# A change to a kernel

A Trainium2 kernel in Tile for eight cores. Each change is traced through the code before it is run; then its result is given, and at the end why.

## The inputs

From the reference program:

~~~python
kernel_name = 'mk_perceiver_d1_seqx_r4_1ae3d5'
~~~

The reference program's inputs, by name, type and shape, before any split over the cores:

~~~text
x: bfloat16 [2, 64, 256]
ctx_1024: bfloat16 [2, 1024, 256]
L0_xattn_Wq: bfloat16 [256, 1024]
L0_xattn_Wkv: bfloat16 [256, 2048]
L0_xattn_null_key: bfloat16 [64]
L0_xattn_null_value: bfloat16 [64]
L0_xattn_Wout: bfloat16 [1024, 256]
L0_xattn_bout: bfloat16 [256]
L0_attn_Wq: bfloat16 [256, 256]
L0_attn_Wk: bfloat16 [256, 256]
L0_attn_Wv: bfloat16 [256, 512]
L0_attn_Wg: bfloat16 [256, 512]
L0_attn_Wgk1: bfloat16 [256, 16]
L0_attn_Wgk2: bfloat16 [16, 256]
L0_attn_bgk2: bfloat16 [256]
L0_attn_Wo: bfloat16 [512, 256]
L0_attn_g_norm_weight: bfloat16 [128]
L0_ffn_wg: bfloat16 [256, 8]
L0_ffn_fc1_w: bfloat16 [8, 1024, 256]
L0_ffn_fc1_b: bfloat16 [8, 1024]
L0_ffn_fc2_w: bfloat16 [8, 1024, 256]
L0_ffn_fc2_b: bfloat16 [8, 256]
L0_ffn_ln_gamma: bfloat16 [256]
L0_ffn_ln_beta: bfloat16 [256]
~~~

## The kernel

This version passes the check below.

~~~python
import math
import ml_dtypes
import numpy as np
from concourse import bass, mybir
BF = mybir.dt.bfloat16
F32 = mybir.dt.float32
ACT = mybir.ActivationFunctionType
ALU = mybir.AluOpType
AX = mybir.AxisListType
STAGE = 0
HEAD4 = ("core_a", "core_b")
ALL8 = ("core_a", "core_b", "hbm")
def input_shard_spec():
    return {
        "ctx_1024": ("hbm", None, None),
        "L0_xattn_Wq": (None, HEAD4),
        "L0_attn_Wq": (None, HEAD4),
        "L0_attn_Wk": (None, HEAD4),
        "L0_attn_Wv": (None, HEAD4),
        "L0_attn_Wg": (None, HEAD4),
        "L0_attn_Wgk2": (None, HEAD4),
        "L0_attn_bgk2": (HEAD4,),
        "L0_ffn_fc1_w": (ALL8, None, None),
        "L0_ffn_fc1_b": (ALL8, None),
        "L0_ffn_fc2_w": (ALL8, None, None),
        "L0_ffn_fc2_b": (ALL8, None),
    }
def _constants():
    eye = np.eye(128)
    cols = {}
    parts = []
    pos = 0
    def add(name, a):
        nonlocal pos
        full = np.zeros((128, a.shape[1]))
        full[: a.shape[0]] = a
        cols[name] = (pos, pos + a.shape[1])
        parts.append(full)
        pos += a.shape[1]
    add("ident", eye)
    half = np.arange(128) // 64
    add("block", (half[:, None] == half[None, :]).astype(float))
    add("eye2", np.concatenate([np.eye(64), np.eye(64)], 0))
    t = np.arange(128)
    add("tri", (t[:, None] < t[None, :]).astype(float))
    t = np.arange(64)
    spans, masks = [], []
    for hs in (32, 16, 8, 4, 2, 1):
        mid = t // (2 * hs) * (2 * hs) + hs
        u, tt, mm = t[:, None], t[None, :], mid[None, :]
        left = (tt < mm) & (u > tt) & (u < mm)
        right = (tt >= mm) & (u >= mm) & (u <= tt)
        spans.append((left | right).astype(float))
        same = (t[:, None] // (2 * hs)) == (t[None, :] // (2 * hs))
        masks.append((same & (t[:, None] < mid[:, None]) & (t[None, :] >= mid[None, :])) * 0.125)
    add("spans", np.concatenate(spans, 1))
    diag = np.eye(64) * 0.0625
    add("masks", np.concatenate([np.concatenate(masks[:3] + [diag], 1), np.concatenate(masks[3:] + [diag], 1)], 0))
    add("iota8", np.tile(np.arange(8.0), (128, 1)))
    return np.concatenate(parts, 1).astype(ml_dtypes.bfloat16), cols
def kernel(tc, ins, outs):
    engines = {mybir.EngineType.PE, mybir.EngineType.Activation, mybir.EngineType.DVE}
    with tc.manual_schedule(engines=engines):
        _kernel(tc, {k: v[:] for k, v in ins.items()}, outs[0][:])
def _kernel(tc, ins, out):
    nc = tc.nc
    groups = [list(range(8))]
    PE, V, S, P, SP = nc.tensor, nc.vector, nc.scalar, nc.gpsimd, nc.sync
    const_np, ccols = _constants()
    const_d = nc.inline_tensor(const_np, name="consts")
    NCONST = const_np.shape[1]
    with tc.sbuf_pool(name="sb", bufs=1) as sb:
        def T(name, shape, dt=BF):
            return sb.tile(shape, dt, name=name)
        ctx = T("ctx", [128, 8, 256])
        x = T("x", [128, 256])
        idt = T("idt", [128, 128])
        cs1 = T("cs1", [128, 192])
        cst = T("cst", [128, NCONST - 320])
        wq = T("wq", [128, 2, 256])
        wk = T("wk", [128, 2, 256])
        wv = T("wv", [128, 2, 256])
        wout = T("wout", [128, 8, 256])
        nv = T("nv", [128, 128])
        nk = T("nk", [128, 1])
        aq = T("aq", [128, 2, 64])
        ak = T("ak", [128, 2, 64])
        av = T("av", [128, 2, 128])
        ag = T("ag", [128, 2, 128])
        gk1 = T("gk1", [128, 2, 16])
        gk2 = T("gk2", [16, 64])
        wo = T("wo", [128, 4, 256])
        gnw = T("gnw", [128, 1])
        f1 = T("f1", [128, 8, 256])
        f2 = T("f2", [128, 8, 256])
        wg = T("wg", [128, 2, 8])
        bout = T("bout", [1, 256])
        bgk = T("bgk", [1, 64])
        b1 = T("b1", [1, 1024])
        b2 = T("b2", [1, 256])
        gamma = T("gamma", [128, 256])
        beta = T("beta", [128, 256])
        pid_sp = nc.sync.partition_id()
        pid_v = nc.vector.partition_id()
        ctx_v = ins["ctx_1024"].rearrange("b (p c) d -> (b p) c d", p=128)
        chunk2 = lambda w: w.rearrange("(c p) n -> p c n", p=128)
        row = lambda a: a.rearrange("(o d) -> o d", o=1)
        col = lambda a: a.rearrange("(d o) -> d o", o=1)
        wkv = chunk2(ins["L0_xattn_Wkv"])
        off = (pid_sp // 2) * 256
        SP.dma_start(out=x[:], in_=ins["x"].rearrange("b t d -> (b t) d"))
        SP.dma_start(out=idt[:], in_=const_d[:, 0:128])
        SP.dma_start(out=ctx[:, 0:4], in_=ctx_v[:, 0:4])
        SP.dma_start(out=ctx[:, 4:8], in_=ctx_v[:, 4:8])
        SP.dma_start(out=wk[:], in_=wkv[:, :, bass.ds(off, 256)])
        SP.dma_start(out=wq[:], in_=chunk2(ins["L0_xattn_Wq"]))
        SP.dma_start(out=wv[:], in_=wkv[:, :, bass.ds(off + 1024, 256)])
        SP.dma_start(out=cs1[:], in_=const_d[:, 128:320])
        P.dma_start(out=nk[0:64], in_=col(ins["L0_xattn_null_key"]))
        P.dma_start(out=nk[64:128], in_=col(ins["L0_xattn_null_key"]))
        for j in range(2):
            P.dma_start(out=nv[:, 64 * j : 64 * j + 64], in_=row(ins["L0_xattn_null_value"]).to_broadcast((128, 64)))
        P.dma_start(out=gk1[:], in_=chunk2(ins["L0_attn_Wgk1"]))
        P.dma_start(out=gk2[:], in_=ins["L0_attn_Wgk2"])
        P.dma_start(out=bout[:], in_=row(ins["L0_xattn_bout"]))
        P.dma_start(out=bgk[:], in_=row(ins["L0_attn_bgk2"]))
        SP.dma_start(out=f1[:], in_=ins["L0_ffn_fc1_w"].rearrange("e (p c) d -> (e p) c d", p=128))
        SP.dma_start(out=wout[:], in_=chunk2(ins["L0_xattn_Wout"]))
        SP.dma_start(out=cst[:], in_=const_d[:, 320:])
        SP.dma_start(out=wg[:], in_=chunk2(ins["L0_ffn_wg"]))
        SP.dma_start(out=ak[:], in_=chunk2(ins["L0_attn_Wk"]))
        SP.dma_start(out=aq[:], in_=chunk2(ins["L0_attn_Wq"]))
        SP.dma_start(out=ag[:], in_=chunk2(ins["L0_attn_Wg"]))
        SP.dma_start(out=av[:], in_=chunk2(ins["L0_attn_Wv"]))
        SP.dma_start(out=gnw[:], in_=col(ins["L0_attn_g_norm_weight"]))
        SP.dma_start(out=wo[:], in_=chunk2(ins["L0_attn_Wo"]))
        SP.dma_start(out=b1[:], in_=ins["L0_ffn_fc1_b"])
        SP.dma_start(out=b2[:], in_=ins["L0_ffn_fc2_b"])
        SP.dma_start(out=f2[:], in_=ins["L0_ffn_fc2_w"].rearrange("e (p c) d -> (e p) c d", p=128))
        SP.dma_start(out=gamma[:], in_=row(ins["L0_ffn_ln_gamma"]).to_broadcast((128, 256)))
        SP.dma_start(out=beta[:], in_=row(ins["L0_ffn_ln_beta"]).to_broadcast((128, 256)))
        C = lambda n: cst[:, ccols[n][0] - 320 : ccols[n][1] - 320]
        ident = idt[:]
        tri = C("tri")
        block, eye2 = cs1[:, 0:128], cs1[:, 128:192]
        spans = C("spans")[0:64]
        masks = C("masks").rearrange("p (i t) -> p i t", i=4)
        iota8 = C("iota8")
        S.preload_act_table_set("abs_reciprocal_sqrt_and_small")
        warm = T("warm", [128, 512])
        V.memset(warm[:], 0.0)
        ones_t, nones_t, mean_t = T("ones_t", [128, 128]), T("nones_t", [128, 128]), T("mean_t", [128, 128])
        eps5 = T("eps5", [128, 1], F32)
        V.memset(eps5[:], 1e-5)
        V.memset(ones_t[:], 1.0)
        V.memset(nones_t[:], -1.0)
        V.memset(mean_t[:], 1.0 / 128)
        ones, nones, mean, ones1 = ones_t[:], nones_t[:], mean_t[:], ones_t[0:1]
        qbd = T("qbd", [128, 2, 128])
        V.memset(qbd[:], 0.0)
        def stats(src, name):
            st = T(name + "_st", [128, 6], F32)
            mv = T(name + "_mv", [128, 2], F32)
            V.bn_stats(out=st[:], in_=src)
            V.bn_aggr(out=mv[:], in_=st[:])
            return mv
        def act_rstd(mv, name):
            rs = T(name + "_rs", [128, 1], F32)
            S.activation(rs[:], mv[:, 1:2], ACT.Abs_reciprocal_sqrt, bias=eps5[:])
            return rs
        mine1 = [T(f"mine1{p}", [128, 64]) for p in range(2)]
        every1 = [T(f"every1{p}", [128, 8, 64]) for p in range(2)]
        mine2 = T("mine2", [128, 64])
        every2 = T("every2", [128, 8, 64])
        mine3 = [T(f"mine3{j}", [128, 128]) for j in range(2)]
        every3 = [T(f"every3{j}", [128, 8, 128]) for j in range(2)]
        with tc.psum_pool(name="p1", bufs=1) as p1:
            w1 = lambda name, shape, dt=F32: p1.tile(shape, dt, name=name, tag="w", bufs=3)
            s1 = lambda name, shape, dt=F32: p1.tile(shape, dt, name=name, tag="s", bufs=4)
            wu_cur = [p1.tile([128, 512], F32, name="wu")]
            def fill(n, cols=512):
                for i in range(n):
                    PE.matmul(wu_cur[0][:, 0:cols], warm[:, 0:128], warm[:, 0:cols], start=True, stop=True)
            fill(4)
            fill(1, 256)
            mv0 = stats(x[:], "ln0")
            rs0 = act_rstd(mv0, "ln0")
            S.preload_act_table_set("exp_and_others")
            nkt = T("nkt", [128, 1])
            S.activation(nkt[:], nk[:], ACT.Tanh)
            blockf = T("blockf", [128, 128], F32)
            P.tensor_copy(blockf[:], block)
            ctxT = T("ctxT", [128, 2, 8, 128])
            kT = T("kT", [128, 2, 1024])
            def ctx_tr(h):
                for d in range(2):
                    t_ps = s1("ctxT_ps", [128, 4, 128], BF)
                    for c in range(4):
                        PE.transpose(t_ps[:, c, :], ctx[:, 4 * h + c, 128 * d : 128 * d + 128], ident)
                    V.tensor_copy(ctxT[:, d, 4 * h : 4 * h + 4], t_ps[:])
            def k_proj(p, h):
                k_ps = w1("k_ps", [128, 512])
                for d in range(2):
                    PE.matmul(k_ps[:], wk[:, d, 128 * p : 128 * p + 128], ctxT[:, d, 4 * h : 4 * h + 4, :], start=d == 0, stop=d == 1)
                S.activation(kT[:, p, 512 * h : 512 * h + 512], k_ps[:], ACT.Tanh)
            selb = T("selb", [128, 64])
            V.tensor_copy(selb[:], idt[:, bass.ds((pid_v % 2) * 64, 64)])
            selr0 = T("selr0", [128, 64])
            selm0 = T("selm0", [128, 64])
            V.tensor_scalar(out=selr0[:], in0=selb[:], scalar1=rs0[:], scalar2=None, op0=ALU.mult)
            V.tensor_scalar(out=selm0[:], in0=selb[:], scalar1=mv0[:, 0:1], scalar2=rs0[:], op0=ALU.mult, op1=ALU.mult)
            ctx_tr(0)
            q_ps = w1("q_ps", [128, 512])
            for d in range(2):
                PE.matmul(q_ps[:, 64 * d : 64 * d + 64], x[:, 128 * d : 128 * d + 128], selr0[:], start=True, stop=False)
                PE.matmul(q_ps[:, 64 * d : 64 * d + 64], nones, selm0[:], start=False, stop=True)
            xnT0 = T("xnT0", [128, 2, 64])
            V.tensor_copy(xnT0[:].rearrange("p a t -> p (a t)"), q_ps[:, 0:128])
            ctx_tr(1)
            for p in range(2):
                for d in range(2):
                    PE.matmul(q_ps[:, 128 + 64 * p : 192 + 64 * p], wq[:, d, 128 * p : 128 * p + 128], xnT0[:, d, :], start=d == 0, stop=d == 1)
            for j in range(2):
                sl = slice(64 * j, 64 * j + 64)
                S.activation(qbd[sl, :, sl], q_ps[sl, 128:256].rearrange("p (a q) -> p a q", a=2), ACT.Tanh)
            k_proj(0, 0)
            k_proj(0, 1)
            k_proj(1, 0)
            mx = T("mx", [128, 2, 2], F32)
            nm = T("nm", [128, 2], F32)
            nb = T("nb", [128, 2], F32)
            ncol = T("ncol", [128, 2], F32)
            pexp = T("pexp", [128, 2, 8, 128])
            PT = T("PT", [128, 2, 8, 128])
            v_sb = T("v_sb", [128, 8, 128])
            cT = T("cT", [128, 2, 128])
            acc = T("acc", [128, 2, 2], F32)
            pn = T("pn", [128, 2], F32)
            rd = T("rd", [128, 2], F32)
            dg = T("dg", [128, 2, 64], F32)
            dgn = T("dgn", [128, 2, 128])
            rdr = T("rdr", [128, 2, 64], F32)
            s_ps = {}
            def score(p, h):
                t_ = s_ps[p, h] = s1("s_ps", [128, 512])
                PE.matmul(t_[:], qbd[:, p, :], kT[:, p, 512 * h : 512 * h + 512], start=True, stop=True)
                V.tensor_reduce(out=mx[:, p, h : h + 1], in_=t_[:], axis=AX.X, op=ALU.max)
            def row_max(p):
                V.tensor_scalar(out=nm[:, p : p + 1], in0=mx[:, p, 0:1], scalar1=mx[:, p, 1:2], scalar2=ncol[:, p : p + 1], op0=ALU.max, op1=ALU.max)
                V.tensor_scalar(out=nb[:, p : p + 1], in0=nm[:, p : p + 1], scalar1=-0.125, scalar2=None, op0=ALU.mult)
            def exp_half(p, h):
                S.activation(pexp[:, p, 4 * h : 4 * h + 4].rearrange("p c j -> p (c j)"), s_ps[p, h][:], ACT.Exp, scale=0.125, bias=nb[:, p : p + 1], accum_out=acc[:, p, h : h + 1])
            def v_proj(i):
                t_ = w1("v_ps", [128, 4, 128])
                for k in range(4):
                    for d in range(2):
                        PE.matmul(t_[:, k, :], ctxT[:, d, 4 * i + k, :], wv[:, d, 128:256], start=d == 0, stop=d == 1)
                S.copy(v_sb[:, 4 * i : 4 * i + 4], t_[:])
            def c_half(h, c_ps):
                for d in range(2):
                    for c in range(4 * h, 4 * h + 4):
                        PE.matmul(c_ps[:, d, :], ctx[:, c, 128 * d : 128 * d + 128], PT[:, 0, c, :], start=c + d == 0, stop=c == 7, skip_group_check=True)
            def p_tr(p, h):
                t_ = w1("pT_ps", [128, 4, 128], BF)
                for c in range(4):
                    PE.transpose(t_[:, c, :], pexp[:, p, 4 * h + c, :], ident)
                return t_
            def p_cp(p, h, t_):
                V.tensor_copy(PT[:, p, 4 * h : 4 * h + 4], t_[:])
            def p_tr_split(p, h):
                for k in range(2):
                    t_ = w1("pT_ps", [128, 2, 128], BF)
                    for c in range(2):
                        PE.transpose(t_[:, c, :], pexp[:, p, 4 * h + 2 * k + c, :], ident)
                    dst = PT[:, p, 4 * h + 2 * k : 4 * h + 2 * k + 2]
                    (S.copy if k else V.tensor_copy)(dst, t_[:])
            def null_exp(p):
                S.activation(pn[:, p : p + 1], ncol[:, p : p + 1], ACT.Exp, scale=0.125, bias=nb[:, p : p + 1])
                P.tensor_scalar(out=dgn[:, p], in0=ident, scalar1=pn[:, p : p + 1], scalar2=None, op0=ALU.mult)
            def den_sum(p):
                V.tensor_scalar(out=rd[:, p : p + 1], in0=acc[:, p, 0:1], scalar1=acc[:, p, 1:2], scalar2=pn[:, p : p + 1], op0=ALU.add, op1=ALU.add)
            def den_rec(p):
                V.reciprocal(rd[:, p : p + 1], rd[:, p : p + 1])
            def den_diag(p):
                V.tensor_scalar(out=dg[:, p], in0=eye2, scalar1=rd[:, p : p + 1], scalar2=None, op0=ALU.mult)
            def o_null(p, o_ps):
                PE.matmul(o_ps[:], nv[:], dgn[:, p], start=False, stop=True, skip_group_check=True)
            def o_half(h, o_ps):
                for c in range(4 * h, 4 * h + 4):
                    PE.matmul(o_ps[:], v_sb[:, c, :], PT[:, 1, c, :], start=c == 0, stop=False, skip_group_check=True)
            def r_rep(p):
                r_ps = s1("r_ps", [128, 64])
                PE.matmul(r_ps[:], blockf[:], dg[:, p], start=True, stop=True)
                S.copy(rdr[:, p], r_ps[:])
            def o_done(p, o_ps):
                for j in range(2):
                    sl = slice(64 * j, 64 * j + 64)
                    V.tensor_tensor(out=mine1[p][sl, :], in0=o_ps[sl, sl], in1=rdr[sl, p], op=ALU.mult)
            score(0, 0)
            k_proj(1, 1)
            n_ps = w1("n_ps", [128, 2])
            for p in range(2):
                PE.matmul(n_ps[:, p : p + 1], qbd[:, p, :], nkt[:], start=True, stop=True)
            S.copy(ncol[:], n_ps[:])
            score(0, 1)
            v_proj(0)
            score(1, 0)
            row_max(0)
            score(1, 1)
            v_proj(1)
            exp_half(0, 0)
            exp_half(0, 1)
            null_exp(0)
            row_max(1)
            exp_half(1, 0)
            exp_half(1, 1)
            null_exp(1)
            c_ps, o0_ps = s1("c_ps", [128, 2, 128]), s1("o_ps", [128, 128])
            o1_ps = w1("o_ps", [128, 128])
            p_cp(0, 0, p_tr(0, 0))
            p_cp(0, 1, p_tr(0, 1))
            den_sum(0)
            c_half(0, c_ps)
            den_rec(0)
            p_cp(1, 0, p_tr(1, 0))
            c_half(1, c_ps)
            S.copy(cT[:], c_ps[:])
            den_diag(0)
            den_sum(1)
            den_rec(1)
            p_tr_split(1, 1)
            den_diag(1)
            r_rep(0)
            o_half(0, o1_ps)
            for d in range(2):
                PE.matmul(o0_ps[:], wv[:, d, 0:128], cT[:, d, :], start=d == 0, stop=False, skip_group_check=True)
            o_null(0, o0_ps)
            r_rep(1)
            o_half(1, o1_ps)
            o_null(1, o1_ps)
            o_done(0, o0_ps)
            o_done(1, o1_ps)
            with tc.collective(replica_groups=groups, shared_outs=[every1[0][:], every1[1][:]], sems=2) as cc:
                inc = []
                for p in range(2):
                    inc.append(cc.remote_dma_broadcast_einops(every1[p][:], mine1[p][:], remote_sem=cc.sems[p], repeat="R p t -> S p R t"))
                for p in range(2):
                    cc.wait_inc(cc.sems[p], inc[p], acquire=[every1[p][:]])
            S.preload_act_table_set("abs_reciprocal_sqrt_and_small")
        with tc.psum_pool(name="p2", bufs=1, reuse_waits="tile") as p2:
            bank = lambda name, shape, dt=F32: p2.tile(shape, dt, name=name, tag="bank", bufs=6)
            wu_cur[0] = p2.tile([128, 512], F32, name="wu2")
            xacc = p2.tile([128, 256], F32, name="xacc", tag="xacc", bufs=1)
            PE.matmul(xacc[:], ident, x[:], start=True, stop=False, skip_group_check=True)
            PE.matmul(xacc[:], ones1, bout[:], start=False, stop=False, skip_group_check=True)
            g_ps = bank("g_ps", [16, 2, 128], BF)
            for d in range(2):
                PE.transpose(g_ps[:, d, :], gk1[:, d, :], ident)
            gk1T = T("gk1T", [16, 2, 128])
            V.tensor_copy(gk1T[:], g_ps[:])
            cs_ps = bank("cs_ps", [128, 8])
            for d in range(2):
                PE.matmul(cs_ps[:], ones, wg[:, d, :], start=d == 0, stop=d == 1)
            f1T = T("f1T", [128, 2, 8, 128])
            def f1_tr(d):
                t_ps = bank("f1T_ps", [128, 8, 128], BF)
                for c in range(8):
                    PE.transpose(t_ps[:, c, :], f1[:, c, 128 * d : 128 * d + 128], ident)
                return t_ps
            def f1_cp(d, t_ps):
                for i in range(2):
                    V.tensor_copy(f1T[:, d, 4 * i : 4 * i + 4], t_ps[:, 4 * i : 4 * i + 4])
            f1_cp(0, f1_tr(0))
            gw_ps = bank("gw_ps", [128, 2, 64])
            for d in range(2):
                PE.matmul(gw_ps[:, d, :], gk1T[:, d, :], gk2[:], start=True, stop=True)
            wgk = T("wgk", [128, 2, 64])
            V.tensor_copy(wgk[:], gw_ps[:])
            pidf = T("pidf", [128, 1], F32)
            V.tensor_copy(pidf[:], iota8[:, bass.ds(pid_v, 1)])
            cs = T("cs", [128, 8], F32)
            V.tensor_copy(cs[:], cs_ps[:])
            fill(1)
            for p in range(2):
                for g in range(4):
                    PE.matmul(xacc[:], every1[p][:, 2 * g : 2 * g + 2, :], wout[:, 2 * g + p, :], start=False, stop=p == 1 and g == 3, skip_group_check=True)
            if STAGE == 1:
                o_sb = T("o_sb", [128, 256])
                V.tensor_copy(o_sb[:], xacc[:])
                SP.dma_start(out=out.rearrange("b t d -> (b t) d"), in_=o_sb[:])
                return
            f1_ps = f1_tr(1)
            fill(3)
            mv1 = stats(xacc[:], "ln1")
            x1b = T("x1b", [128, 256])
            S.copy(x1b[:], xacc[:])
            rs1 = act_rstd(mv1, "ln1")
            S.preload_act_table_set("natural_log_exp_and_others")
            selr = T("selr", [128, 64])
            selm = T("selm", [128, 64])
            V.tensor_scalar(out=selr[:], in0=selb[:], scalar1=rs1[:], scalar2=None, op0=ALU.mult)
            V.tensor_scalar(out=selm[:], in0=selb[:], scalar1=mv1[:, 0:1], scalar2=rs1[:], op0=ALU.mult, op1=ALU.mult)
            xT_ps = bank("xT_ps", [128, 2, 64])
            for d in range(2):
                PE.matmul(xT_ps[:, d, :], x1b[:, 128 * d : 128 * d + 128], selr[:], start=True, stop=False)
                PE.matmul(xT_ps[:, d, :], nones, selm[:], start=False, stop=True)
            xnT1 = T("xnT1", [128, 2, 2, 64])
            V.tensor_copy(xnT1[:, :, 0, :], xT_ps[:])
            S.copy(xnT1[:, :, 1, :], xT_ps[:])
            f1_cp(1, f1_ps)
            fill(1)
            z_ps = bank("z_ps", [64, 64])
            PE.matmul(z_ps[:], ones1[:, 0:64], bgk[:], start=True, stop=False)
            for d in range(2):
                PE.matmul(z_ps[:], xnT1[:, d, 0, :], wgk[:, d, :], start=False, stop=d == 1)
            qk_ps = bank("qk_ps", [128, 2, 64])
            for i, w in enumerate((ak, aq)):
                for d in range(2):
                    for r in range(2):
                        PE.matmul(qk_ps[64 * r : 64 * r + 64, i, :], w[:, d, :], xnT1[:, d, 0, :], start=d == 0, stop=d == 1, skip_group_check=True)
            gt_ps = bank("gt_ps", [128, 64])
            for d in range(2):
                PE.matmul(gt_ps[:], ag[:, d, :], xnT1[:, d, 0, :], start=d == 0, stop=d == 1)
            v_ps = bank("v_ps", [128, 128])
            for d in range(2):
                PE.matmul(v_ps[:], xnT1[:, d], av[:, d, :], start=d == 0, stop=d == 1)
            za = T("za", [64, 64], F32)
            zm = T("zm", [64, 64])
            ez = T("ez", [64, 64], F32)
            lsp = T("lsp", [64, 64])
            S.activation(za[:], z_ps[:], ACT.Abs)
            V.tensor_scalar(out=zm[:], in0=z_ps[:], scalar1=0.0, scalar2=-1.0, op0=ALU.min, op1=ALU.mult)
            S.activation(ez[:], za[:], ACT.Exp, scale=-1.0)
            S.activation(lsp[:], ez[:], ACT.Ln, bias=1.0)
            d_ps = bank("d_ps", [128, 192])
            for i, w in enumerate((zm, lsp)):
                for r in range(2):
                    PE.matmul(d_ps[64 * r : 64 * r + 64, :], w[:], spans[:, 192 * r : 192 * r + 192], start=i == 0, stop=i == 1, skip_group_check=True)
            fill(3)
            KQ = T("KQ", [128, 2, 4, 64])
            KE, QE = KQ[:, 0], KQ[:, 1]
            V.tensor_copy(KQ[:, :, 3, :], qk_ps[:])
            ge = T("ge", [128, 64], F32)
            gg = T("gg", [128, 64], F32)
            gate = T("gate", [128, 64], F32)
            E = T("E", [128, 3, 64])
            S.activation(E[:].rearrange("p i t -> p (i t)"), d_ps[:], ACT.Exp, scale=-1.0 / 16.0)
            V.tensor_tensor(out=KQ[:, :, 0:3, :], in0=E[:].rearrange("p (a i) t -> p a i t", a=1).to_broadcast((128, 2, 3, 64)), in1=KQ[:, :, 3:4, :].to_broadcast((128, 2, 3, 64)), op=ALU.mult)
            vr = T("vr", [128, 128])
            S.copy(vr[:], v_ps[:])
            S.activation(ge[:], gt_ps[:], ACT.Exp, scale=-1.0)
            S.preload_act_table_set("abs_reciprocal_sqrt_and_small")
            a_ps = bank("a_ps", [128, 4, 64])
            for i in (3, 0, 1, 2):
                for r in range(2):
                    sl = slice(64 * r, 64 * r + 64)
                    PE.matmul(a_ps[sl, i, :], KE[sl, i, :], QE[sl, i, :], start=True, stop=True)
            fill(2)
            am = T("am", [128, 4, 64])
            V.tensor_tensor(out=am[:], in0=a_ps[:], in1=masks, op=ALU.mult)
            oT_ps = bank("oT_ps", [128, 64])
            for i in range(4):
                PE.matmul(oT_ps[:], vr[:], am[:, i, :], start=i == 0, stop=i == 3)
            V.tensor_scalar(out=gg[:], in0=gt_ps[:], scalar1=gnw[:], scalar2=None, op0=ALU.mult)
            V.tensor_scalar(out=ge[:], in0=ge[:], scalar1=1.0, scalar2=None, op0=ALU.add)
            V.reciprocal(ge[:], ge[:])
            V.tensor_tensor(out=gate[:], in0=gg[:], in1=ge[:], op=ALU.mult)
            fill(1, 256)
            sq = T("sq", [128, 64])
            S.activation(sq[:], oT_ps[:], ACT.Square)
            ms_ps = bank("ms_ps", [128, 64])
            PE.matmul(ms_ps[:], mean, sq[:], start=True, stop=True)
            og = T("og", [128, 64], F32)
            V.tensor_tensor(out=og[:], in0=oT_ps[:], in1=gate[:], op=ALU.mult)
            rms = T("rms", [128, 64], F32)
            S.activation(rms[:], ms_ps[:], ACT.Abs_reciprocal_sqrt, bias=eps5[:])
            V.tensor_tensor(out=mine2[:], in0=og[:], in1=rms[:], op=ALU.mult)
            with tc.collective(replica_groups=groups, shared_outs=[every2[:]], sems=1) as cc:
                (recv,) = cc.sems
                inc = cc.remote_dma_broadcast_einops(every2[:], mine2[:], remote_sem=recv, repeat="R p t -> S p R t")
                cc.wait_inc(recv, inc, acquire=[every2[:]])
            b1v = b1[:].rearrange("o (p c) -> o c p", c=8)
            h_ps = []
            for half in range(2):
                t_ = bank("h_ps", [128, 4, 128])
                h_ps.append(t_)
                for i in range(4):
                    PE.matmul(t_[:, i, :], b1v[:, 4 * half + i, :], ones1, start=i == 0, stop=False, skip_group_check=True)
            y_ps = []
            for j in range(2):
                t_ = bank("y_ps", [128, 128])
                y_ps.append(t_)
                PE.matmul(t_[:], ones1, b2[:, 128 * j : 128 * j + 128], start=True, stop=False, skip_group_check=True)
            fill(3)
            for c in range(4):
                PE.matmul(xacc[:], every2[:, 2 * c : 2 * c + 2, :], wo[:, c, :], start=False, stop=c == 3, skip_group_check=True)
            if STAGE == 2:
                o_sb = T("o_sb", [128, 256])
                V.tensor_copy(o_sb[:], xacc[:])
                SP.dma_start(out=out.rearrange("b t d -> (b t) d"), in_=o_sb[:])
                return
            mv2 = stats(xacc[:], "ln2")
            fill(3)
            x2h = T("x2h", [128, 256])
            S.copy(x2h[:], xacc[:])
            rs2 = act_rstd(mv2, "ln2")
            S.preload_act_table_set("silu_and_others")
            x2l = T("x2l", [128, 256])
            V.tensor_tensor(out=x2l[:], in0=xacc[:], in1=x2h[:], op=ALU.subtract)
            xr_ps = bank("xr_ps", [128, 2, 2, 128], BF)
            for i, src in enumerate((x2h, x2l)):
                for d in range(2):
                    PE.transpose(xr_ps[:, i, d, :], src[:, 128 * d : 128 * d + 128], ident)
            dr = T("dr", [128, 128])
            dm = T("dm", [128, 128])
            V.tensor_scalar(out=dr[:], in0=ident, scalar1=rs2[:], scalar2=None, op0=ALU.mult)
            V.tensor_scalar(out=dm[:], in0=ident, scalar1=mv2[:, 0:1], scalar2=rs2[:], op0=ALU.mult, op1=ALU.mult)
            nmr = T("nmr", [128, 1], F32)
            V.tensor_scalar(out=nmr[:], in0=mv2[:, 0:1], scalar1=rs2[:], scalar2=-1.0, op0=ALU.mult, op1=ALU.mult)
            xn_ps = bank("xn_ps", [128, 2, 128])
            for d in range(2):
                PE.matmul(xn_ps[:, d, :], x2h[:, 128 * d : 128 * d + 128], dr[:], start=True, stop=False)
                PE.matmul(xn_ps[:, d, :], nones, dm[:], start=False, stop=True)
            xrT = T("xrT", [128, 2, 2, 128])
            V.tensor_copy(xrT[:], xr_ps[:])
            lg_ps = bank("lg_ps", [128, 8])
            for i in range(2):
                for d in range(2):
                    PE.matmul(lg_ps[:], xrT[:, i, d, :], wg[:, d, :], start=i + d == 0, stop=i + d == 2)
            xnT2 = T("xnT2", [128, 2, 128])
            V.tensor_copy(xnT2[:], xn_ps[:])
            hs = T("hs", [128, 8, 128])
            def fc1(half):
                for i in range(4):
                    for d in range(2):
                        PE.matmul(h_ps[half][:, i, :], f1T[:, d, 4 * half + i, :], xnT2[:, d, :], start=False, stop=d == 1, skip_group_check=True)
            def silu(half):
                S.activation(hs[:, 4 * half : 4 * half + 4], h_ps[half][:], ACT.Silu)
            fc1(0)
            fc1(1)
            lg = T("lg", [128, 8], F32)
            V.scalar_tensor_tensor(out=lg[:], in0=cs[:], scalar=mv2[:, 0:1], in1=lg_ps[:], op0=ALU.mult, op1=ALU.subtract, reverse1=True)
            m8 = T("m8", [128, 8], F32)
            i8 = T("i8", [128, 8], mybir.dt.uint32)
            V.max(out=m8[:], in_=lg[:])
            hd = T("hd", [128, 8], F32)
            V.tensor_scalar(out=hd[:], in0=m8[:], scalar1=m8[:, 0:1], scalar2=rs2[:], op0=ALU.subtract, op1=ALU.mult)
            V.max_index(i8[:], m8[:], lg[:])
            th = T("th", [128, 8], F32)
            S.activation(th[:], hd[:], ACT.Tanh, scale=0.5)
            silu(0)
            silu(1)
            xn2 = T("xn2", [128, 256], F32)
            xhi = T("xhi", [128, 256])
            S.activation(xn2[:], xacc[:], ACT.Identity, scale=rs2[:], bias=nmr[:])
            S.copy(xhi[:], xn2[:])
            S.preload_act_table_set("abs_reciprocal_sqrt_and_small")
            mk = T("mk", [128, 2])
            V.tensor_scalar(out=mk[:], in0=i8[:, 0:2], scalar1=pidf[:], scalar2=None, op0=ALU.is_equal)
            loc_ps = bank("loc_ps", [128, 2])
            PE.matmul(loc_ps[:], tri, mk[:], start=True, stop=False, skip_group_check=True)
            PE.matmul(loc_ps[:, 1:2], ones, mk[:, 0:1], start=False, stop=True, skip_group_check=True)
            n8 = T("n8", [128, 8], F32)
            es = T("es", [128, 8], F32)
            Z = T("Z", [128, 1], F32)
            s2 = T("s2", [128, 1], F32)
            kp = T("kp", [128, 2], F32)
            wk_ = T("wk_", [128, 2], F32)
            wtok = T("wtok", [128, 1], F32)
            V.tensor_scalar(out=n8[:], in0=th[:], scalar1=-1.0, scalar2=1.0, op0=ALU.mult, op1=ALU.add)
            V.reciprocal(n8[:], n8[:])
            V.scalar_tensor_tensor(out=kp[:], in0=loc_ps[:], scalar=40.0, in1=mk[:], op0=ALU.is_lt, op1=ALU.mult)
            V.scalar_tensor_tensor(out=es[:], in0=th[:], scalar=1.0, in1=n8[:], op0=ALU.add, op1=ALU.mult)
            V.tensor_reduce(out=Z[:], in_=es[:], axis=AX.X, op=ALU.add)
            V.tensor_tensor(out=s2[:], in0=es[:, 0:1], in1=es[:, 1:2], op=ALU.add)
            V.tensor_tensor(out=wk_[:], in0=kp[:], in1=es[:, 0:2], op=ALU.mult)
            V.scalar_tensor_tensor(out=s2[:], in0=Z[:], scalar=1.1920929e-07, in1=s2[:], op0=ALU.mult, op1=ALU.max)
            V.tensor_tensor(out=wtok[:], in0=wk_[:, 0:1], in1=wk_[:, 1:2], op=ALU.add)
            V.reciprocal(s2[:], s2[:])
            for j in range(2):
                for c in range(8):
                    PE.matmul(y_ps[j][:], hs[:, c, :], f2[:, c, 128 * j : 128 * j + 128], start=False, stop=c == 7, skip_group_check=True)
                V.tensor_scalar(out=mine3[j][:], in0=y_ps[j][:], scalar1=wtok[:], scalar2=s2[:], op0=ALU.mult, op1=ALU.mult)
            with tc.collective(replica_groups=groups, shared_outs=[every3[0][:], every3[1][:]], sems=2) as cc:
                inc = []
                for j in range(2):
                    inc.append(cc.remote_dma_broadcast_einops(every3[j][:], mine3[j][:], remote_sem=cc.sems[j], repeat="R p d -> S p R d"))
                for j in range(2):
                    cc.wait_inc(cc.sems[j], inc[j], acquire=[every3[j][:]])
            xlo = T("xlo", [128, 256])
            V.tensor_tensor(out=xlo[:], in0=xn2[:], in1=xhi[:], op=ALU.subtract)
            xb = T("xb", [128, 256], F32)
            V.tensor_tensor(out=xb[:], in0=xacc[:], in1=beta[:], op=ALU.add)
            r_ps = bank("r_ps", [128, 256])
            PE.matmul(r_ps[:], ident, xhi[:], start=True, stop=False, skip_group_check=True)
            fill(2)
            PE.matmul(r_ps[:], ident, xlo[:], start=False, stop=False, skip_group_check=True)
            fill(1)
            for j in range(2):
                for r in range(8):
                    PE.matmul(r_ps[:, 128 * j : 128 * j + 128], ident, every3[j][:, r, :], start=False, stop=r == 7, skip_group_check=True)
            mv3 = stats(r_ps[:], "ln3")
            gd = T("gd", [128, 256], F32)
            V.scalar_tensor_tensor(out=gd[:], in0=r_ps[:], scalar=mv3[:, 0:1], in1=gamma[:], op0=ALU.subtract, op1=ALU.mult)
            rs3 = act_rstd(mv3, "ln3")
            fin = T("fin", [128, 256])
            V.scalar_tensor_tensor(out=fin[:], in0=gd[:], scalar=rs3[:], in1=xb[:], op0=ALU.mult, op1=ALU.add)
            SP.dma_start(out=out.rearrange("b t d -> (b t) d"), in_=fin[:])
~~~

## The check

Each version is built for the chip and then run in the instruction-level simulator with its race detector on. The run must end, and the outputs must be finite and agree with the reference within bounds. A version can fail by a data race, a semaphore race, a deadlock, NaN or inf, wrong values, a read of memory that it has not written, or a refusal by the build. The simulator fills memory that was never written with NaN and refuses most reads of bytes that still belong to an earlier tile. Tile gives a tile its slot at its first write; tiles of one tag take their slots in the order in which the code first writes them, while other ready work may be reordered; a deadlock over slots is found when the kernel is built.

## Change 1, to the kernel above

~~~diff
--- before.py
+++ after.py
@@ -164,6 +164,8 @@
             V.bn_stats(out=st[:], in_=src)
             V.bn_aggr(out=mv[:], in_=st[:])
             return mv
+        def bc(t_, n):
+            return t_[:].rearrange("p (a t) -> p a t", a=1).to_broadcast((128, 2, n))
         def act_rstd(mv, name):
             rs = T(name + "_rs", [128, 1], F32)
             S.activation(rs[:], mv[:, 1:2], ACT.Abs_reciprocal_sqrt, bias=eps5[:])
@@ -398,15 +400,16 @@
             S.preload_act_table_set("natural_log_exp_and_others")
             selr = T("selr", [128, 64])
             selm = T("selm", [128, 64])
+            V.tensor_scalar(out=selm[:], in0=selb[:], scalar1=mv1[:, 0:1], scalar2=None, op0=ALU.mult)
             V.tensor_scalar(out=selr[:], in0=selb[:], scalar1=rs1[:], scalar2=None, op0=ALU.mult)
-            V.tensor_scalar(out=selm[:], in0=selb[:], scalar1=mv1[:, 0:1], scalar2=rs1[:], op0=ALU.mult, op1=ALU.mult)
-            xT_ps = bank("xT_ps", [128, 2, 64])
-            for d in range(2):
-                PE.matmul(xT_ps[:, d, :], x1b[:, 128 * d : 128 * d + 128], selr[:], start=True, stop=False)
-                PE.matmul(xT_ps[:, d, :], nones, selm[:], start=False, stop=True)
+            xT_ps = bank("xT_ps", [128, 3, 64])
+            for d in range(2):
+                PE.matmul(xT_ps[:, d, :], x1b[:, 128 * d : 128 * d + 128], selb[:], start=d == 0, stop=False, skip_group_check=True)
+            PE.matmul(xT_ps[:, 0:2, :], nones, bc(selm, 64), start=False, stop=True, skip_group_check=True)
+            PE.matmul(xT_ps[:, 2, :], ones, selr[:], start=True, stop=True, skip_group_check=True)
             xnT1 = T("xnT1", [128, 2, 2, 64])
-            V.tensor_copy(xnT1[:, :, 0, :], xT_ps[:])
-            S.copy(xnT1[:, :, 1, :], xT_ps[:])
+            for i in range(2):
+                V.tensor_tensor(out=xnT1[:, :, i, :], in0=xT_ps[:, 0:2, :], in1=xT_ps[:, 2:3, :].to_broadcast((128, 2, 64)), op=ALU.mult)
             f1_cp(1, f1_ps)
             fill(1)
             z_ps = bank("z_ps", [64, 64])
@@ -444,11 +447,14 @@
             gg = T("gg", [128, 64], F32)
             gate = T("gate", [128, 64], F32)
             E = T("E", [128, 3, 64])
+            S.activation(ge[:], gt_ps[:], ACT.Exp, scale=-1.0)
+            S.activation(ge[:], ge[:], ACT.Ln, bias=1.0)
+            V.tensor_scalar(out=gg[:], in0=gt_ps[:], scalar1=gnw[:], scalar2=None, op0=ALU.mult)
             S.activation(E[:].rearrange("p i t -> p (i t)"), d_ps[:], ACT.Exp, scale=-1.0 / 16.0)
             V.tensor_tensor(out=KQ[:, :, 0:3, :], in0=E[:].rearrange("p (a i) t -> p a i t", a=1).to_broadcast((128, 2, 3, 64)), in1=KQ[:, :, 3:4, :].to_broadcast((128, 2, 3, 64)), op=ALU.mult)
             vr = T("vr", [128, 128])
+            S.activation(ge[:], ge[:], ACT.Exp, scale=-1.0)
             S.copy(vr[:], v_ps[:])
-            S.activation(ge[:], gt_ps[:], ACT.Exp, scale=-1.0)
             S.preload_act_table_set("abs_reciprocal_sqrt_and_small")
             a_ps = bank("a_ps", [128, 4, 64])
             for i in (3, 0, 1, 2):
@@ -461,9 +467,6 @@
             oT_ps = bank("oT_ps", [128, 64])
             for i in range(4):
                 PE.matmul(oT_ps[:], vr[:], am[:, i, :], start=i == 0, stop=i == 3)
-            V.tensor_scalar(out=gg[:], in0=gt_ps[:], scalar1=gnw[:], scalar2=None, op0=ALU.mult)
-            V.tensor_scalar(out=ge[:], in0=ge[:], scalar1=1.0, scalar2=None, op0=ALU.add)
-            V.reciprocal(ge[:], ge[:])
             V.tensor_tensor(out=gate[:], in0=gg[:], in1=ge[:], op=ALU.mult)
             fill(1, 256)
             sq = T("sq", [128, 64])
@@ -486,11 +489,9 @@
                 h_ps.append(t_)
                 for i in range(4):
                     PE.matmul(t_[:, i, :], b1v[:, 4 * half + i, :], ones1, start=i == 0, stop=False, skip_group_check=True)
-            y_ps = []
-            for j in range(2):
-                t_ = bank("y_ps", [128, 128])
-                y_ps.append(t_)
-                PE.matmul(t_[:], ones1, b2[:, 128 * j : 128 * j + 128], start=True, stop=False, skip_group_check=True)
+            yb = bank("y_ps", [128, 256])
+            y_ps = [yb[:, 0:128], yb[:, 128:256]]
+            PE.matmul(yb[:], ones1, b2[:], start=True, stop=False, skip_group_check=True)
             fill(3)
             for c in range(4):
                 PE.matmul(xacc[:], every2[:, 2 * c : 2 * c + 2, :], wo[:, c, :], start=False, stop=c == 3, skip_group_check=True)
@@ -504,31 +505,34 @@
             x2h = T("x2h", [128, 256])
             S.copy(x2h[:], xacc[:])
             rs2 = act_rstd(mv2, "ln2")
-            S.preload_act_table_set("silu_and_others")
+            dm = T("dm", [128, 128])
+            V.tensor_scalar(out=dm[:], in0=ident, scalar1=mv2[:, 0:1], scalar2=None, op0=ALU.mult)
             x2l = T("x2l", [128, 256])
             V.tensor_tensor(out=x2l[:], in0=xacc[:], in1=x2h[:], op=ALU.subtract)
             xr_ps = bank("xr_ps", [128, 2, 2, 128], BF)
-            for i, src in enumerate((x2h, x2l)):
-                for d in range(2):
-                    PE.transpose(xr_ps[:, i, d, :], src[:, 128 * d : 128 * d + 128], ident)
+            xrT = T("xrT", [128, 2, 2, 128])
+            for d in range(2):
+                PE.transpose(xr_ps[:, 0, d, :], x2h[:, 128 * d : 128 * d + 128], ident)
+            S.copy(xrT[:, 0], xr_ps[:, 0])
+            S.preload_act_table_set("silu_and_others")
+            xn_ps = bank("xn_ps", [128, 3, 128])
+            for d in range(2):
+                PE.matmul(xn_ps[:, d, :], x2h[:, 128 * d : 128 * d + 128], ident, start=d == 0, stop=False, skip_group_check=True)
+            PE.matmul(xn_ps[:, 0:2, :], nones, bc(dm, 128), start=False, stop=True, skip_group_check=True)
+            for d in range(2):
+                PE.transpose(xr_ps[:, 1, d, :], x2l[:, 128 * d : 128 * d + 128], ident)
             dr = T("dr", [128, 128])
-            dm = T("dm", [128, 128])
             V.tensor_scalar(out=dr[:], in0=ident, scalar1=rs2[:], scalar2=None, op0=ALU.mult)
-            V.tensor_scalar(out=dm[:], in0=ident, scalar1=mv2[:, 0:1], scalar2=rs2[:], op0=ALU.mult, op1=ALU.mult)
-            nmr = T("nmr", [128, 1], F32)
-            V.tensor_scalar(out=nmr[:], in0=mv2[:, 0:1], scalar1=rs2[:], scalar2=-1.0, op0=ALU.mult, op1=ALU.mult)
-            xn_ps = bank("xn_ps", [128, 2, 128])
-            for d in range(2):
-                PE.matmul(xn_ps[:, d, :], x2h[:, 128 * d : 128 * d + 128], dr[:], start=True, stop=False)
-                PE.matmul(xn_ps[:, d, :], nones, dm[:], start=False, stop=True)
-            xrT = T("xrT", [128, 2, 2, 128])
-            V.tensor_copy(xrT[:], xr_ps[:])
-            lg_ps = bank("lg_ps", [128, 8])
+            PE.matmul(xn_ps[:, 2, :], ones, dr[:], start=True, stop=True, skip_group_check=True)
+            V.tensor_copy(xrT[:, 1], xr_ps[:, 1])
+            rt_ps = bank("rt_ps", [128, 16])
+            lg_ps, loc_ps = rt_ps[:, 0:8], rt_ps[:, 8:10]
             for i in range(2):
                 for d in range(2):
-                    PE.matmul(lg_ps[:], xrT[:, i, d, :], wg[:, d, :], start=i + d == 0, stop=i + d == 2)
+                    PE.matmul(lg_ps, xrT[:, i, d, :], wg[:, d, :], start=i + d == 0, stop=i + d == 2, skip_group_check=True)
             xnT2 = T("xnT2", [128, 2, 128])
-            V.tensor_copy(xnT2[:], xn_ps[:])
+            V.tensor_tensor(out=xnT2[:], in0=xn_ps[:, 0:2, :], in1=xn_ps[:, 2:3, :].to_broadcast((128, 2, 128)), op=ALU.mult)
+            nmr = T("nmr", [128, 1], F32)
             hs = T("hs", [128, 8, 128])
             def fc1(half):
                 for i in range(4):
@@ -539,7 +543,7 @@
             fc1(0)
             fc1(1)
             lg = T("lg", [128, 8], F32)
-            V.scalar_tensor_tensor(out=lg[:], in0=cs[:], scalar=mv2[:, 0:1], in1=lg_ps[:], op0=ALU.mult, op1=ALU.subtract, reverse1=True)
+            V.scalar_tensor_tensor(out=lg[:], in0=cs[:], scalar=mv2[:, 0:1], in1=lg_ps, op0=ALU.mult, op1=ALU.subtract, reverse1=True)
             m8 = T("m8", [128, 8], F32)
             i8 = T("i8", [128, 8], mybir.dt.uint32)
             V.max(out=m8[:], in_=lg[:])
@@ -556,9 +560,9 @@
             S.copy(xhi[:], xn2[:])
             S.preload_act_table_set("abs_reciprocal_sqrt_and_small")
             mk = T("mk", [128, 2])
+            V.tensor_scalar(out=nmr[:], in0=mv2[:, 0:1], scalar1=rs2[:], scalar2=-1.0, op0=ALU.mult, op1=ALU.mult)
             V.tensor_scalar(out=mk[:], in0=i8[:, 0:2], scalar1=pidf[:], scalar2=None, op0=ALU.is_equal)
-            loc_ps = bank("loc_ps", [128, 2])
-            PE.matmul(loc_ps[:], tri, mk[:], start=True, stop=False, skip_group_check=True)
+            PE.matmul(loc_ps, tri, mk[:], start=True, stop=False, skip_group_check=True)
             PE.matmul(loc_ps[:, 1:2], ones, mk[:, 0:1], start=False, stop=True, skip_group_check=True)
             n8 = T("n8", [128, 8], F32)
             es = T("es", [128, 8], F32)
@@ -569,7 +573,7 @@
             wtok = T("wtok", [128, 1], F32)
             V.tensor_scalar(out=n8[:], in0=th[:], scalar1=-1.0, scalar2=1.0, op0=ALU.mult, op1=ALU.add)
             V.reciprocal(n8[:], n8[:])
-            V.scalar_tensor_tensor(out=kp[:], in0=loc_ps[:], scalar=40.0, in1=mk[:], op0=ALU.is_lt, op1=ALU.mult)
+            V.scalar_tensor_tensor(out=kp[:], in0=loc_ps, scalar=40.0, in1=mk[:], op0=ALU.is_lt, op1=ALU.mult)
             V.scalar_tensor_tensor(out=es[:], in0=th[:], scalar=1.0, in1=n8[:], op0=ALU.add, op1=ALU.mult)
             V.tensor_reduce(out=Z[:], in_=es[:], axis=AX.X, op=ALU.add)
             V.tensor_tensor(out=s2[:], in0=es[:, 0:1], in1=es[:, 1:2], op=ALU.add)
@@ -579,8 +583,8 @@
             V.reciprocal(s2[:], s2[:])
             for j in range(2):
                 for c in range(8):
-                    PE.matmul(y_ps[j][:], hs[:, c, :], f2[:, c, 128 * j : 128 * j + 128], start=False, stop=c == 7, skip_group_check=True)
-                V.tensor_scalar(out=mine3[j][:], in0=y_ps[j][:], scalar1=wtok[:], scalar2=s2[:], op0=ALU.mult, op1=ALU.mult)
+                    PE.matmul(y_ps[j], hs[:, c, :], f2[:, c, 128 * j : 128 * j + 128], start=False, stop=c == 7, skip_group_check=True)
+                V.tensor_scalar(out=mine3[j][:], in0=y_ps[j], scalar1=wtok[:], scalar2=s2[:], op0=ALU.mult, op1=ALU.mult)
             with tc.collective(replica_groups=groups, shared_outs=[every3[0][:], every3[1][:]], sems=2) as cc:
                 inc = []
                 for j in range(2):
~~~

### Trace

1. The hunks, in the diff's order.
 - (a) `bc` is a new helper that gives a stride-0 view of a tile as (128, 2, n).
 - (b) LN1: `selm` loses its `rs1` factor and `xT_ps` grows to [128,3,64]. Plane 2 carries rstd, and `xnT1` comes from two `tensor_tensor` calls.
 - (c) Gate: `ge` becomes Exp, Ln, Exp on ScalarE, `gg` moves up, and the add and reciprocal go.
 - (d) `y_ps` becomes two halves of one bank tile `yb` [128,256].
 - (e) LN2: `dm` loses `rs2`, `xn_ps` grows to [128,3,128], the `xr_ps` transposes are split, `lg_ps` and `loc_ps` become views of `rt_ps` [128,16], and `nmr = T(...)` is separated from its write.
 - (f) The write of `nmr` moves to just after `mk = T(...)`, and the separate `loc_ps` tile goes.
 - (g) `y_ps[j]` is used without `[:]`.

2. Helper `bc(selm, 64)`: [128,64] becomes [128,1,64], broadcast to (128,2,64). The matmul writes `xT_ps[:, 0:2, :]`, 128 columns, and the moving side has 2*64 = 128. `bc(dm, 128)` gives 256 columns against 256. Both are bf16 SBUF operands for TensorE and fit one bank.

3. LN1 accumulation flags. For d=0, `start=d == 0` clears the bank's written bits and writes columns 0..63. For d=1 there is no start; columns 64..127 have clear bits, so it overwrites. The `nones` matmul then adds the negative mean over columns 0..127, whose bits are set. Last, plane 2 uses `start=True`: bits clear across the bank, but data in columns 0..127 stays, as the Trainium skill's PSUM page states, and nothing accumulates there later. Bytes: 3*64*4 = 768, under 2048. Algebra: (x - mean) selected, times a plane where `ones` sums `selr` down each column, leaving the selected token's rstd. That equals the old value up to bf16 rounding. The flags close.

4. Operands of the new multiply: `in0=xT_ps[:, 0:2, :]` and `in1=xT_ps[:, 2:3, :].to_broadcast((128, 2, 64))`. Both are PSUM tensors. The PSUM page of the Trainium skill says a VectorE instruction may take at most one tensor input from PSUM, and that a second is read as zeros with no error. On the chip `xnT1` would therefore be zero. The same form recurs in `V.tensor_tensor(out=xnT2[:], in0=xn_ps[:, 0:2, :], in1=xn_ps[:, 2:3, :]...)`. Whether the builder refuses this or the simulator models the zeros is not shown by the printed lines. This is a fault against the hardware rule, with an uncertain way of being reported.

5. Gate. `ge` = exp(-g), then ln(ge + 1), then exp(-that) = 1/(1+exp(-g)): the sigmoid the removed add and reciprocal produced. The preload `natural_log_exp_and_others` is active for all three. Could `gate` read an early `ge`? The final Exp is emitted before `V.tensor_tensor(out=gate[:], ...)`, so the tile dependency orders it. `gnw` was loaded long before. ScalarE and VectorE both read `gt_ps`; Tile serializes same-bank accesses within a tensor.

6. `yb`: 256 fp32 = 1024 bytes. One bias matmul with `start=True` sets bits on all 256 columns. The eight matmuls for j=0 add to 0..127 and those for j=1 add to 128..255, none with start. VectorE reads half 0 while TensorE may want half 1 in the same bank; the same-tensor bank dependency orders them, costing only overlap.

7. Slots of tag "bank", bufs=6. At the router stage the live tiles are h0, h1, yb, xr, xn, rt: six. Before, it was h0, h1, y0, y1, xr, xn, with lg needing a freed one. Demand falls by one or more. `r_ps` comes after h0 has been read by `silu(0)`, so a slot is released without needing `r_ps`. No cycle appears.

8. `rt_ps`: `lg_ps` is columns 0..7 and `loc_ps` columns 8..9. The first `lg_ps` matmul starts; the other three accumulate. `loc_ps` later starts and clears the bank's bits, but `lg_ps` data is kept and its group is over; `mk` itself depends on `i8`, hence on the read of `lg_ps`. The second `loc_ps` matmul adds into column 9, whose bit the first has set. Closed. `xr_ps` split: plane 0 is copied by ScalarE, plane 1 later by VectorE, and both planes are written before `xrT` is used.

9. `nmr`: who writes its bytes before the first read? After hunk (e) only `nmr = T("nmr", [128, 1], F32)` stands there; the old `V.tensor_scalar(out=nmr[:], ...)` is removed. The next use is `S.activation(xn2[:], xacc[:], ACT.Identity, scale=rs2[:], bias=nmr[:])`, unchanged. Then come `S.copy(xhi[:], xn2[:])`, the preload, `mk = T(...)`, and only then the new `V.tensor_scalar(out=nmr[:], ...)`. The write follows the read in the program.

10. Can dependency tracking rescue this? Read-after-write edges come from earlier accesses in trace order. At the activation no earlier writer of `nmr` exists, so the later write can only be ordered after the read. The tile has bufs=1, a single name, and no earlier instance. A tile also gets its slot at its first write, so at this read it has none. On any schedule that keeps traced dependencies, the bias is bytes never written. Those would be NaN in the simulator, reaching `xn2`, `xhi`, `xlo` and the output, unless the read itself is refused first.

11. Weighing. The `nmr` read precedes every write on all schedules, which is certain and shows as a read of unwritten memory. The double-PSUM multiplies break a stated rule and come earlier in the code; if the builder checks them the result would be a refusal, if modelled as zeros, wrong values. The unwritten read is the fault the lines themselves fix, so it is expected to be what is reported, with refusal as the main alternative.

Verdict before the run: it reads memory that it has not written, or goes out of bounds (chance of passing: 2 in 100).

### Result

The version was refused by the build.

~~~text
AssertionError: tensor_tensor: in0 and in1 cannot both be in PSUM; an instruction reads at most one non-scalar input from PSUM (copy one to SBUF first)
~~~

## Trying a fix

Step 4: the message's `in0` and `in1` are `xT_ps` planes 0:2 and 2:3 in the `xnT1` multiply; `xn_ps` repeats it for `xnT2`. Each needs its scale plane in SBUF. Step 9's unwritten `nmr` would surface next, so its write goes before the activation.

~~~diff
--- before.py
+++ after.py
@@ -409,6 +409,8 @@
             PE.matmul(xT_ps[:, 2, :], ones, selr[:], start=True, stop=True, skip_group_check=True)
             xnT1 = T("xnT1", [128, 2, 2, 64])
+            rT1 = T("rT1", [128, 1, 64], F32)
+            V.tensor_copy(rT1[:], xT_ps[:, 2:3, :])
             for i in range(2):
-                V.tensor_tensor(out=xnT1[:, :, i, :], in0=xT_ps[:, 0:2, :], in1=xT_ps[:, 2:3, :].to_broadcast((128, 2, 64)), op=ALU.mult)
+                V.tensor_tensor(out=xnT1[:, :, i, :], in0=xT_ps[:, 0:2, :], in1=rT1[:].to_broadcast((128, 2, 64)), op=ALU.mult)
             f1_cp(1, f1_ps)
             fill(1)
@@ -532,5 +534,7 @@
                     PE.matmul(lg_ps, xrT[:, i, d, :], wg[:, d, :], start=i + d == 0, stop=i + d == 2, skip_group_check=True)
             xnT2 = T("xnT2", [128, 2, 128])
-            V.tensor_tensor(out=xnT2[:], in0=xn_ps[:, 0:2, :], in1=xn_ps[:, 2:3, :].to_broadcast((128, 2, 128)), op=ALU.mult)
+            rT2 = T("rT2", [128, 1, 128], F32)
+            V.tensor_copy(rT2[:], xn_ps[:, 2:3, :])
+            V.tensor_tensor(out=xnT2[:], in0=xn_ps[:, 0:2, :], in1=rT2[:].to_broadcast((128, 2, 128)), op=ALU.mult)
             nmr = T("nmr", [128, 1], F32)
             hs = T("hs", [128, 8, 128])
@@ -555,4 +559,5 @@
             silu(0)
             silu(1)
+            V.tensor_scalar(out=nmr[:], in0=mv2[:, 0:1], scalar1=rs2[:], scalar2=-1.0, op0=ALU.mult, op1=ALU.mult)
             xn2 = T("xn2", [128, 256], F32)
             xhi = T("xhi", [128, 256])
@@ -561,5 +566,4 @@
             S.preload_act_table_set("abs_reciprocal_sqrt_and_small")
             mk = T("mk", [128, 2])
-            V.tensor_scalar(out=nmr[:], in0=mv2[:, 0:1], scalar1=rs2[:], scalar2=-1.0, op0=ALU.mult, op1=ALU.mult)
             V.tensor_scalar(out=mk[:], in0=i8[:, 0:2], scalar1=pidf[:], scalar2=None, op0=ALU.is_equal)
             PE.matmul(loc_ps, tri, mk[:], start=True, stop=False, skip_group_check=True)
~~~

Each multiply now reads one PSUM tensor and one fp32 SBUF tile, and `nmr` is written before `xn2` reads it. The new tiles take 256 and 512 bytes per partition and no PSUM slot. VectorE still waits only for earlier work, so no cycle is added. The remaining risks are the stride-0 moving operand, the written bits across the three-plane banks and the bf16 rounding of the means; all look sound. Chance of passing: 86 in 100.

The patched version passed the check.

The run confirms that both multiplies and the moved `nmr` write pass together; the patched version was not run on a chip. The patch cures the fault: one input of each multiply now lies in SBUF. It adds two VectorE copies, and the write of `nmr` now stands ahead of the activation that reads it, still later than before change 1. That `nmr` would surface next was a forecast, as no run tested either mend alone.

## Why change 1 failed

The rule that decides the case is the operand limit, which stands in the message and on the PSUM page of the Trainium skill: a VectorE instruction takes at most one tensor input from PSUM. Before the change the moving operands `selr`, `selm`, `dr` and `dm` all held rstd, so the matmul results were already scaled and plain copies took them out of PSUM. A second rule covers `nmr`: a read needs an earlier write in the code, since a later one is ordered after the read.

On a chip. The build refuses this version, so no program exists and nothing reaches a chip.

The trace in hindsight. Step 4 found the cause and quoted both multiplies, but left open whether the builder refuses or the simulator returns zeros. Step 11 then ranked the unwritten `nmr` read above it, and the verdict forecast a read of unwritten memory. An illegal operand pair can be refused while the instruction is being built, before any simulated read, and the check's own list includes "a refusal by the build". Both operands were visibly PSUM views, so a refusal by the build should have ranked first.

Steps 9 and 10 named a second fault, and the code bears them out: in change 1 the only write of `nmr` follows its read. The patched version puts that write ahead of the activation. What the unwritten read alone would give was not run.

Step 7 does not run the slots in order, but its six-tile list holds: `gt_ps`, `oT_ps` and the other earlier tiles of the tag have their last reads ahead of the router stage. The patched version takes no further PSUM slot, and its build met no deadlock.

To carry over. When a change replaces a PSUM evacuation copy by a VectorE `tensor_tensor`, check the memory of both inputs: two PSUM views, even of one tile, are refused at build, ahead of any fault that needs a run. The limit holds for the tensor inputs of a VectorE instruction; a pointer scalar does not count, nor, by the PSUM page, do the inputs of the `MATCH_VALUE_LOAD` + `FIND_INDEX_8` and `MATCH_VALUE_LOAD` + `MATCH_REPLACE_8` pairs.
